# A change to a kernel

A Trainium2 kernel in Tile. Each change is traced through the code before it is run; then its result is given, and at the end why.

## The inputs

From the reference program:

~~~python
kernel_name = 'mk_prb_d2_jaxref_r8_3d2618'
~~~

The reference program's inputs, by name, type and shape:

~~~text
L0_attn_x: float32 [16, 512, 128]
L0_attn_wq_w: float32 [128, 128]
L0_attn_wk_w: float32 [128, 128]
L0_attn_wv_w: float32 [128, 128]
L0_attn_q_norm_w: float32 [128]
L0_attn_k_norm_w: float32 [128]
L0_attn_alpha_w: float32 [1, 8192]
L0_attn_theta_w: float32 [1, 8192]
L0_attn_eta_w: float32 [1, 8192]
L0_attn_mem_w0: float32 [256, 128]
L0_attn_mem_w1: float32 [128, 256]
L0_attn_mem_ln_w: float32 [128]
L0_ffn_conv_w: float32 [128, 128, 3]
L0_ffn_conv_b: float32 [128]
L0_ffn_wqkv: float32 [384, 128]
L0_ffn_bqkv: float32 [384]
L0_ffn_wo: float32 [128, 128]
L0_ffn_bo: float32 [128]
L0_ffn_ln1_g: float32 [128]
L0_ffn_ln1_b: float32 [128]
L0_ffn_gate_w: float32 [128, 8]
L0_ffn_gate_b: float32 [8]
L0_ffn_w1: float32 [8, 128, 512]
L0_ffn_b1: float32 [8, 512]
L0_ffn_w2: float32 [8, 512, 128]
L0_ffn_b2: float32 [8, 128]
L0_ffn_ln2_g: float32 [128]
L0_ffn_ln2_b: float32 [128]
L1_attn_Wqkv_w: float32 [384, 128]
L1_attn_Wqkv_b: float32 [384]
L1_attn_conv_w: float32 [128, 128, 3]
L1_attn_conv_b: float32 [128]
L1_attn_out_w: float32 [128, 128]
L1_attn_out_b: float32 [128]
L1_ffn_gate_weight: float32 [32, 128]
L1_ffn_gate_up_proj: float32 [32, 192, 128]
L1_ffn_down_proj: float32 [32, 128, 96]
~~~

## The kernel

This version passes the check below. Parts that the changes do not touch are left out, as marked.

~~~python
from contextlib import ExitStack
import numpy as np
import concourse.bass as bass
import concourse.tile as tile
from concourse import mybir
from concourse._compat import with_exitstack
F32 = mybir.dt.float32
I32 = mybir.dt.int32
FR = mybir.dt.float32r
BF = mybir.dt.bfloat16
AF = mybir.ActivationFunctionType
ALU = mybir.AluOpType
AX = mybir.AxisListType
P = 128
B, S, D = 16, 512, 128
N = B * S
TB = S // P
CHUNK = 64
NC = S // CHUNK
INTER = 256
HEADS, DH = 16, 8
NG = 4
# ... lines 23 to 25 left out
NTILE = N // P
BASE_LR = 0.01
SCALE = 1.0 / float(np.sqrt(DH))
BIG = 3.0e38
XW = D + EXP1
ROWSA = ["qn", "kn", "mln", "g1", "b1n", "bv0", "bo0"]
ROWSB = ["g2", "b2n", "bv1", "bo1"]
COLS = {"cb0": 0, "bq0": 1, "bk0": 2, "bq1": 3, "bk1": 4, "cb1": 5, "iota": 6, "fb": 7}
NCOLS = 7 + EXP0 * 4
CONST = {"ident": 128, "ones": 128}
CONST0 = {"selp": 128, "mjc": 64, "mc": 8, "w3": 192}
CONST1 = {"tri": 128, "caus": 128, "eoff": 32}
PA = {"wq": 128, "wk": 128, "wv": 128, "mem": 512, "w1T": 256}
PB = {"cw": 384, "wq": 128, "wk": 128, "wv": 128, "wo": 128}
PD = {"wq": 128, "wk": 128, "wv": 128, "cw": 384, "wo": 128, "gw": 32}
def offsets(table):
    out, at = {}, 0
    for name, width in table.items():
        out[name] = (at, at + width)
        at += width
    return out, at
class Pack:
    def __init__(self, t, table):
        self.t, (self.at, _) = t, offsets(table)
    def __call__(self, name):
        lo, hi = self.at[name]
        return self.t[:, lo:hi]
def bc(ap, axis, n):
    u = ap.unsqueeze(axis)
    shape = list(u.shape)
    shape[axis] = n
    return u.to_broadcast(shape)
@with_exitstack
def network(ctx: ExitStack, tc: tile.TileContext, a, out):
    nc = tc.nc
    PSUM = bass.MemoryType.PSUM
    const = ctx.enter_context(tc.tile_pool(name="const", bufs=1))
    dram = ctx.enter_context(tc.tile_pool(name="dram", bufs=1, space=bass.MemoryType.DRAM))
    sm = ctx.enter_context(tc.tile_pool(name="sm", bufs=4))
    acc = dram.tile([N + P, D], F32, name="acc")
    ao = dram.tile([B, P, TB, D], F32, name="ao")
    x1d = dram.tile([2, B, P, S], F32, name="x1d")
    xw = dram.tile([N, XW], F32, name="xw")
    xt = dram.tile([2, B, P, S], F32, name="xt")
    ctab = dram.tile([EXP1 * NTILE, P], F32, name="ctab")
    zrow = dram.tile([2, NH, S], F32, name="zrow")
    rowd = {n: [dram.tile([NT8, 2, 32, S], F32, name=f"{n}{i}") for i in range(3)] for n in ("rq", "rk", "r2")}
    tops = [dram.tile([16, S], F32, name=f"top{i}") for i in range(4)]
    acc_b = acc[0:N, :].rearrange("(b t p) d -> b p t d", t=TB, p=P)
    xw_b = xw.rearrange("(b t p) d -> b p t d", t=TB, p=P)
    ctab_v = ctab.rearrange("(e i) n -> e i n", i=NTILE)
    x_b = a["x"].rearrange("b (t p) d -> b p t d", p=P)
    out_b = out.rearrange("b (t p) d -> b p t d", p=P)
    def load(pool, name, shape):
        t = pool.tile(shape, F32, bufs=1, name="sb_" + name)
        nc.sync.dma_start(t, a[name])
        return t
    def load_rows(pool, name, names):
        t = pool.tile([P, len(names) * D], F32, bufs=1, name="sb_" + name)
        nc.sync.dma_start(t, a[name].partition_broadcast(P))
        return {n: t[:, i * D : (i + 1) * D] for i, n in enumerate(names)}
    C = Pack(load(const, "const", [P, sum(CONST.values())]), CONST)
    ident, ones = C("ident"), C("ones")
    cols = load(const, "cols", [P, NCOLS])
    gw0 = load(const, "gw0", [P, EXP0])
    eb2 = load(const, "eb2", [EXP0, D])
    nhalf = const.tile([P, 8], F32, name="nhalf")
    nc.gpsimd.memset(nhalf, -0.5)
    phalf = const.tile([P, 1], F32, name="phalf")
    nc.gpsimd.memset(phalf, 0.5)
    totT = const.tile([EXP1, NTILE], F32, name="totT")
    row = load_rows(const, "rowsC", ["gb"])
    def col(name, i=0):
        k = COLS[name] + i
        return cols[:, k : k + 1]
    pools, done = {}, set()
    def after(*marks):
        while not all(m in done for m in marks):
            yield
    def work(name):
        return pools["ps"].tile([P, 512], F32, tag="work", bufs=pools["work"], name=name)
    def toks(ap):
        return ap.rearrange("p (t d) -> p t d", d=P)
    def flat(ap):
        return ap.rearrange("p t d -> p (t d)")
    def mm(o, lhsT, rhs, start=True, stop=True):
        nc.tensor.matmul(o, lhsT=lhsT, rhs=rhs, start=start, stop=stop)
    def rsqrt(dst, src, scale, eps, n):
        t = sm.tile([P, n], F32, tag="rs_t", name="rs_t")
        nc.gpsimd.tensor_scalar(t, src, scale, eps, ALU.mult, ALU.add)
        nc.gpsimd.tensor_tensor(dst, t, nhalf[:, :n], ALU.pow)
    def moments(src, out):
        st = sm.tile([P, TB, 6], F32, tag="ln_st", name="ln_st")
        mv = sm.tile([P, TB, 2], F32, tag="ln_mv", name="ln_mv")
        rs = sm.tile([P, TB], F32, tag="ln_rs", name="ln_rs")
        for t in range(TB):
            nc.vector.bn_stats(st[:, t, :], src[:, t, :])
            nc.vector.bn_aggr(mv[:, t, :], st[:, t, :])
            if t == 1:
                yield
        rsqrt(rs, mv[:, :, 1], 1.0, 1e-5, TB)
        out.append((mv, rs))
        yield
    def layernorm(dst, src, gain=None, shift=None):
        got = []
        yield from moments(src, got)
        mv, rs = got[0]
        for t in range(TB):
            nc.gpsimd.tensor_scalar(
                dst[:, t, :], src[:, t, :], mv[:, t, 0:1], rs[:, t : t + 1], ALU.subtract, ALU.mult
            )
            if t % 2 == 1:
                yield
        if gain is not None:
            nc.gpsimd.tensor_tensor(dst, dst, bc(gain, 1, TB), ALU.mult)
            yield
            nc.gpsimd.tensor_tensor(dst, dst, bc(shift, 1, TB), ALU.add)
            yield
    def turn4(src, name="tp"):
        tp = work(name)
        for t in range(4):
            nc.tensor.transpose(tp[:, t * P : (t + 1) * P], src(t), ident)
        return tp
    def transpose_tokens(dst, src):
        nc.scalar.copy(dst, turn4(lambda t: src[:, t, :]))
    def rms_rows(dst, y, n, pool):
        ss = sm.tile([P, n], F32, tag="ss", name="ss")
        for t in range(n):
            sq = pool.tile([P, D], F32, tag="junk", name="sq")
            nc.scalar.activation(sq, y[:, t, :], AF.Square, accum_out=ss[:, t : t + 1])
        rsqrt(dst, ss, 1.0 / D, 1e-6, n)
    def idle(n):
        for _ in range(n):
            yield
    class Turns:
        def __init__(self, stages):
            self.stages, self.live, self.turn = stages, [], 0
        def run(self, until=None):
            while (self.stages or self.live) and (until is None or not until()):
                self.live += [x[1:] for x in self.stages if x[0] <= self.turn]
                self.stages = [x for x in self.stages if x[0] > self.turn]
                self.live.sort(key=lambda x: x[0])
                self.live = [x for x in self.live if next(x[1], StopIteration) is not StopIteration]
                self.turn += 1
    def padded_values(pool, i):
        vp = pool.tile([P, TB, HEADS, 32], F32, bufs=1, name=f"vp{i}")
        nc.gpsimd.memset(vp, 0.0)
        for j in range(2):
            nc.gpsimd.memset(
                vp.rearrange("p t (b j) x -> p (t b) j x", j=2)[:, :, j, 16 * j + DH : 16 * j + DH + 1], 1.0
            )
        return vp
    def key_rows(pool, i):
        kx = pool.tile([P, NH, S], FR, bufs=1, name=f"kx{i}")
        nc.gpsimd.memset(kx.bitcast(F32), 1.0)
        return kx
    def split_rows(att, p, bias, order, dst):
        hi = att.tile([P, S], FR, tag="hi", bufs=1, name="hi")
        lo = att.tile([P, S], FR, tag="lo", bufs=1, name="lo")
        nc.scalar.activation(hi, p, AF.Identity, bias=bias)
        yield
        nc.vector.scalar_tensor_tensor(lo, p, bias, hi.bitcast(F32), ALU.add, ALU.subtract)
        at = dst.rearrange("t r (d j) s -> j (t r d) s", j=4)
        for j in range(4):
            nc.sync.dma_start(at[j], (hi, lo)[order[j]].bitcast(F32))
        yield
    def project_values(w, bias, src, vp):
        pv = work("pv")
        for t in range(TB):
            mm(pv[:, t * P : (t + 1) * P], src[:, t * P : (t + 1) * P], w)
        yield
        v = vp.rearrange("p t (b j) x -> p t b j x", j=2)
        src = pv.rearrange("p (t b j x) -> p t b j x", t=TB, j=2, x=DH)
        b8 = bias.rearrange("p (b j x) -> p b j x", j=2, x=DH)
        for j in range(2):
            nc.vector.tensor_tensor(
                v[:, :, :, j, 16 * j : 16 * j + DH], src[:, :, :, j, :], bc(b8[:, :, j, :], 1, TB), ALU.add
            )
        yield
    def widths(causal):
        for i in range(TB):
            n = S if not causal else S - i * P
            per = {S: 1, 3 * P: 1, 2 * P: 2, P: 4}[n]
            for t in range(0, NH, per):
                yield i, n, per, t
    def rows_in(pool, kx, c, src_q, src_k):
        q = pool.tile([P, NH, S], FR, tag="qx", bufs=pools["qx"], name="qx")
        for r in range(2):
            for dst, src in ((q, src_q), (kx, src_k)):
                nc.sync.dma_start(
                    dst[64 * r : 64 * r + 32, :, :].bitcast(F32),
                    src[NH * c : NH * c + NH, r].rearrange("t x s -> x t s"),
                )
            nc.sync.dma_start(q[64 * r + 32 : 64 * r + 34, :, :].bitcast(F32), zrow)
        return q
    ntop = [0]
    def largest(att, q, k, causal):
        nm = att.tile([P, TB, 2, NH], F32, tag="nm", name="nm")
        for i, n, per, t in widths(causal):
            qt = TB - 1 - i
            s = pools["ps"].tile([P, 2, 512], F32, tag="p1", bufs=pools["p1"], name="s1")
            sv = s[:, :, 0 : per * n].rearrange("p r (i n) -> p r i n", i=per)
            for u in range(per):
                for r in range(2):
                    rr = slice(64 * r, 64 * r + 34)
                    mm(sv[:, r, u, :], q[rr, t + u, qt * P : (qt + 1) * P], k[rr, t + u, :n])
            if causal:
                for r in range(2):
                    dg = sv[:, r, :, n - P : n]
                    nc.vector.tensor_tensor(dg, dg, bc(row["caus"], 1, per), ALU.add)
            nc.vector.tensor_reduce(nm[:, qt, :, t : t + per], sv, AX.X, ALU.max, negate=True)
            yield
        mp = att.tile([P, TB, 2, 2, NH], F32, tag="mp", name="mp")
        nc.vector.tensor_copy(mp[:, :, :, 0, :].bitcast(FR), nm)
        nc.vector.tensor_tensor(mp[:, :, :, 1, :].bitcast(FR), nm, mp[:, :, :, 0, :], ALU.subtract)
        yield
        tp = work("tpm")[0:16, :]
        for t in range(TB):
            nc.tensor.transpose(tp[:, t * P : (t + 1) * P], mp[:, t].rearrange("p r i x -> p (r i x)"), ident)
        m = att.tile([16, S], FR, tag="m", bufs=1, name="m")
        nc.scalar.copy(m, tp)
        at = tops[ntop[0] % 4]
        ntop[0] += 1
        nc.sync.dma_start(at, m.bitcast(F32))
        for r in range(2):
            nc.sync.dma_start(
                q[64 * r + 32 : 64 * r + 34, :, :].bitcast(F32),
                at[8 * r : 8 * r + 8, :].rearrange("(i t) s -> i t s", t=NH),
            )
        yield
    def weighted(att, q, k, vp, c, causal, cn):
        cnv = cn.rearrange("p t (a c j d) -> p (t a) c j d", c=2, j=2, d=DH)
        old, later = [], []
        pc = pools["ps"].tile([P, 512], F32, tag="ctx", bufs=1, name="pc")
        def values(heads):
            for kt, n, t, r, e in heads:
                g = 2 * (t % 2) + r
                j = t // 2
                mm(
                    pc[32 * g : 32 * g + 32, S - n :], vp[:, kt, 4 * g + 2 * c + j, :], e,
                    start=(kt == 0 and j == 0), stop=(kt == TB - 1 and j == 1),
                )
            if kt == TB - 1 and t == NH - 1:
                cs = att.tile([P, S], F32, tag="cs", bufs=1, name="cs")
                nc.scalar.copy(cs, pc)
                later.append(cs)
        def tail(n):
            for _ in range(n):
                if len(old) >= 4:
                    values([old.pop(0) for _ in range(4)])
        for kt, n, per, t in widths(causal):
            s = pools["ps"].tile([P, 2, 512], F32, tag="p2", bufs=pools["p2"], name="s2")
            sv = s[:, :, 0 : per * n].rearrange("p r (i n) -> p r i n", i=per)
            for u in range(per):
                for r in range(2):
                    rr = slice(64 * r, 64 * r + 34)
                    mm(sv[:, r, u, :], k[rr, t + u, kt * P : (kt + 1) * P], q[rr, t + u, S - n :])
            tail(2)
            e = att.tile([P, 2, 512], F32, tag="e", bufs=pools["e"], name="e")
            nc.scalar.activation(e[:, :, 0 : per * n], s[:, :, 0 : per * n], AF.Exp, scale=SCALE)
            ev = e[:, :, 0 : per * n].rearrange("p r (i n) -> p r i n", i=per)
            if causal:
                for r in range(2):
                    nc.gpsimd.affine_select(
                        out=ev[:, r, :, 0:P], in_=ev[:, r, :, 0:P], pattern=[[0, per], [1, P]],
                        compare_op=ALU.is_ge, fill=0.0, base=0, channel_multiplier=-1,
                    )
            for u in range(per):
                for r in range(2):
                    old.append((kt, n, t + u, r, ev[:, r, u, :]))
            yield
        while old:
            tail(1)
            yield
        cs = later[0]
        tp = turn4(lambda t: cs[:, t * P : (t + 1) * P], "tpc")
        yield
        tv = tp.rearrange("p (b j x) -> p b j x", j=2, x=16)
        rec = sm.tile([P, TB * NG, 2], F32, tag="rec", name="rec")
        nc.vector.reciprocal(rec, tv[:, :, :, DH])
        nc.vector.tensor_tensor(cnv[:, :, c], tv[:, :, :, 0:DH], bc(rec, 3, DH), ALU.mult)
        yield
    def conv(o, w, src):
        mm(o, w(1), src, stop=False)
        mm(o[:, 1:S], w(0), src[:, 0 : S - 1], start=False, stop=False)
        mm(o[:, 0 : S - 1], w(2), src[:, 1:S], start=False)
    def ffn(ff, b, slots):
        yield from after(("x1", b))
        ac = ff.tile([P, TB, D], F32, tag="x1", bufs=1, name="ac")
        nc.sync.dma_start(flat(ac), x1d[0, b])
        x1T = ff.tile([P, S], F32, tag="x1T", bufs=1, name="x1T")
        nc.sync.dma_start(x1T, x1d[1, b])
        w1, w2 = {}, {}
        def fetch1(e):
            w1[e] = ff.tile([P, DFF], F32, tag="ew1", bufs=2, name="ew1")
            nc.sync.dma_start(w1[e], a["ew1"][:, e, :])
        def fetch2(e):
            w2[e] = ff.tile([P, 4, D], F32, tag="ew2", bufs=2, name="ew2")
            nc.sync.dma_start(w2[e], a["ew2"][:, e])
        fetch1(0)
        fetch2(0)
        yield from idle(2)
        pr = sm.tile([P, TB, EXP0], F32, tag="pr", bufs=2, name="pr")
        prT = ff.tile([EXP0, S], F32, tag="prT", bufs=1, name="prT")
        def gate():
# ... lines 331 to 334 left out
            mx = sm.tile([P, TB], F32, tag="mx", name="mx")
            nc.vector.tensor_tensor(pr, pgt, bc(row["gb"][:, 0:EXP0], 1, TB), ALU.add)
            nc.vector.tensor_reduce(mx, pr, AX.X, ALU.max)
            nc.vector.tensor_tensor(pr, pr, bc(mx, 2, EXP0), ALU.subtract)
            yield
            nc.scalar.activation(pr, pr, AF.Exp)
            yield
            sp = sm.tile([P, TB], F32, tag="sp", name="sp")
# ... lines 343 to 347 left out
            for t in range(TB):
                nc.tensor.transpose(ptp[0:EXP0, t * P : (t + 1) * P], pr[:, t, :], ident)
            nc.scalar.copy(prT, ptp[0:EXP0, :])
            yield from idle(2)
            pb2 = toks(work("pb2"))
            for t in range(TB):
                mm(pb2[:, t, :], prT[:, t * P : (t + 1) * P], eb2)
            y = ff.tile([P, TB, D], F32, tag="y", bufs=2, name="y")
            nc.scalar.copy(flat(y), flat(pb2))
            nc.gpsimd.tensor_tensor(ac, ac, y, ALU.add)
            yield
        hs, pye = {}, [None]
        def first(i):
            e, f = divmod(i, 4)
            if e + 1 < EXP0 and f < 2:
                (fetch1, fetch2)[f](e + 1)
            ph = work("phe")
            mm(ph, w1[e][:, f * P : (f + 1) * P], x1T)
            hs[i] = ff.tile([P, S], F32, tag="hTe", bufs=3, name="hTe")
            nc.scalar.activation(hs[i], ph, AF.Relu, bias=col("fb", i))
        def second(i):
# ... lines 369 to 372 left out
            for t in range(TB):
                nc.tensor.matmul(
                    pye[0][:, t, :], lhsT=h[:, t * P : (t + 1) * P], rhs=w2[e][:, f, :],
                    start=(f == 0 and t == 0), stop=(f == 3), skip_group_check=True,
                )
            if f == 3:
                y = ff.tile([P, TB, D], F32, tag="y", bufs=2, name="y")
# ... lines 380 to 384 left out
        for i in range(1, n):
            units += [(first, i), (second, i - 1)]
        units.append((second, n - 1))
        gating, at = gate(), 0
        for turn in range(slots):
            while at < len(units) and at * slots < (turn + 1) * len(units):
                units[at][0](units[at][1])
                at += 1
# ... lines 393 to 395 left out
        nc.sync.dma_start(x1d[0, b], flat(ac))
        done.add(("ffn", b))
        yield
    ORDERED = {mybir.EngineType.PE}
    NT = B // 2
    stage = ExitStack()
    st = stage.enter_context(tc.tile_pool(name="state", bufs=1))
    A = Pack(load(st, "pa", [P, sum(PA.values())]), PA)
    row.update(load_rows(st, "rowsA", ROWSA))
    for n in ("wq", "wk", "wv"):
        nc.scalar.mul(A(n), A(n), 0.5)
    th = st.tile([P, NT, NC], F32, name="th")
    gates = st.tile([P, 2, NC], F32, name="gates")
    beta = st.tile([P, NC], F32, name="beta")
# ... lines 410 to 414 left out
    surp = st.tile([P, 2 * INTER], F32, name="surp")
    nc.gpsimd.memset(surp, 0.0)
    sln = st.tile([P, D], F32, name="sln")
    nc.gpsimd.memset(sln, 0.0)
    def logistic(ap):
        nc.vector.tensor_scalar(ap, ap, 0.5, 0.5, ALU.mult, ALU.add)
    with tc.tile_pool(name="p0", bufs=3) as p0, tc.tile_pool(name="p01", bufs=1) as p01, \
            tc.tile_pool(name="ps0", bufs=2, space=PSUM) as ps0:
        pools.update(ps=ps0, work=4)
        zero = p01.tile([P, D], F32, name="zero")
        nc.gpsimd.memset(zero, 0.0)
# ... lines 426 to 428 left out
        xnT = p01.tile([P, N], F32, name="xnT")
        for b in range(B):
            xb = p0.tile([P, TB, D], F32, tag="xb", name="xb")
            nc.sync.dma_start(xb, x_b[b])
            xn = p0.tile([P, TB, D], F32, tag="xn", name="xn")
            got = []
            for _ in moments(xb, got):
                pass
            (mv, rs), = got
            for t in range(TB):
                nc.vector.tensor_scalar(
# ... lines 440 to 448 left out
        g3 = p01.tile([P, 3], F32, name="g3")
        nc.vector.tensor_copy(g3, pg[:, 0:3])
        gr = p01.tile([P, 80], F32, name="gr")
# ... lines 452 to 465 left out
    s1 = stage.enter_context(tc.tile_pool(name="scan", bufs=1))
    att = stage.enter_context(tc.tile_pool(name="attA", bufs=2))
    fa = stage.enter_context(tc.tile_pool(name="fa", bufs=2))
    ffa = stage.enter_context(tc.tile_pool(name="ffa", bufs=1))
    psA = stage.enter_context(tc.tile_pool(name="psA", bufs=2, space=PSUM))
    stage.enter_context(tc.manual_schedule(engines=ORDERED))
    pools.update(ps=psA, p1=1, p2=1, work=3, qx=3, e=3)
    Wt = Pack(load(fa, "pb", [P, sum(PB.values())]), PB)
    vps = [padded_values(fa, i) for i in range(2)]
    kxs = [key_rows(fa, i) for i in range(3)]
    def silu_half(dst, lhs, w):
        p = work("pj")
        for t in range(4):
            mm(p[:, t * D : (t + 1) * D], lhs(t), w)
        nc.scalar.activation(dst, p, AF.Tanh)
        yield
        nc.vector.scalar_tensor_tensor(dst, dst, 1.0, p, ALU.add, ALU.mult)
        yield
    def side(*parts):
        going, parts = [], list(parts)
        while parts or going:
            if parts:
                going.append(parts.pop(0))
            going = [g for g in going if next(g, StopIteration) is not StopIteration]
            yield
    def tokens_of(c):
        xc = s1.tile([P, B, CHUNK], F32, tag="gy", name="xc")
        nc.sync.dma_start(xc, xt[0].rearrange("b p (c t) -> c p b t", t=CHUNK)[c])
        return xc.rearrange("p b t -> p (b t)")
    def scan():
        xc = tokens_of(0)
        yield from idle(2)
        for c in range(NC):
            es = s1.tile([P, 2 * INTER + D], F32, tag="es", name="es")
            eb = s1.tile([P, 2 * INTER + D], F32, tag="eb", name="eb")
# ... lines 501 to 504 left out
            ln2 = sm.tile([P, D], F32, tag="ln2", bufs=2, name="ln2")
            nc.gpsimd.tensor_tensor(ln2, ln, ln, ALU.mult)
            k = s1.tile([P, NT, D], F32, tag="k", name="k")
            v = s1.tile([P, NT, D], F32, tag="v", name="v")
            def half(dst, w, q):
                return silu_half(
                    flat(dst[:, 4 * q : 4 * q + 4, :]),
                    lambda t: xc[:, (4 * q + t) * P : (4 * q + t + 1) * P], A(w),
                )
            yield from side(half(k, "wk", 0), half(k, "wk", 1), half(v, "wv", 0), half(v, "wv", 1))
            rk = sm.tile([P, NT], F32, tag="r_k", name="r_k")
# ... lines 516 to 521 left out
            kT = s1.tile([P, NT * P], F32, tag="kT", name="kT")
            for q in range(2):
                nc.scalar.copy(kT[:, q * S : (q + 1) * S], turn4(lambda t: k[:, 4 * q + t, :]))
                yield
            h = s1.tile([P, NT, INTER], F32, tag="h", name="h")
            ds = s1.tile([P, NT, INTER], F32, tag="ds", name="ds")
            def hidden(q):
# ... lines 529 to 532 left out
                sg = s1.tile([P, 2, INTER], F32, tag="sg", bufs=2, name="sg")
# ... lines 534 to 542 left out
            hT = s1.tile([P, 2, NT * P], F32, tag="hT", name="hT")
            for q in range(2):
                for i in range(2):
                    tp = turn4(lambda t: h[:, 4 * q + t, i * P : (i + 1) * P])
                    nc.scalar.copy(hT[:, i, q * S : (q + 1) * S], tp)
                    yield
            ry = sm.tile([P, NT], F32, tag="r_y", name="r_y")
            yh = s1.tile([P, NT, D], F32, tag="yh", name="yh")
            def read(q):
# ... lines 552 to 558 left out
                half = slice(4 * q, 4 * q + 4)
                nc.scalar.copy(yh[:, half, :], py)
                rms_rows(ry[:, half], yh[:, half, :], 4, s1)
                yield from idle(3)
# ... lines 563 to 565 left out
            gy = s1.tile([P, NT, D], F32, tag="gy", name="gy")
            nc.gpsimd.tensor_tensor(gy, yh, bc(ln, 1, NT), ALU.mult)
            nc.gpsimd.tensor_tensor(gy, gy, kv, ALU.add)
            g2 = s1.tile([P, 2, NT, D], F32, tag="hT", name="g2")
# ... lines 570 to 580 left out
            m = sm.tile([P, NT], F32, tag="m", name="m")
# ... lines 582 to 587 left out
            tr = sm.tile([P, NT], F32, tag="tr", name="tr")
# ... lines 589 to 594 left out
            dyT = s1.tile([P, NT * P], F32, tag="kT", name="dyT")
            for q in range(2):
                nc.scalar.copy(dyT[:, q * S : (q + 1) * S], turn4(lambda t: dy[:, 4 * q + t, :]))
                yield
            def back(q):
                pp = work("pdh").rearrange("p (t i) -> p t i", i=INTER)
                for t in range(2):
                    mm(pp[:, t, :], dyT[:, (2 * q + t) * P : (2 * q + t + 1) * P], w1)
                dq = ds[:, 2 * q : 2 * q + 2, :]
                yield
                nc.vector.tensor_tensor(dq, dq, pp, ALU.mult)
                yield
            yield from side(*[back(q) for q in range(4)])
            pgr = work("pgr")
            for q in range(4):
# ... lines 610 to 619 left out
            n2 = sm.tile([P, 2], F32, tag="n2", name="n2")
            junk = s1.tile([P, 2 * INTER], F32, tag="sg", bufs=2, name="junk")
            nc.scalar.activation(junk, pgr, AF.Square, accum_out=n2[:, 0:1])
            nc.scalar.activation(junk[:, 0:D], pln, AF.Square, accum_out=n2[:, 1:2])
            gsb = s1.tile([P, 2 * INTER + D], F32, tag="gsb", name="gsb")
            nc.scalar.copy(gsb[:, 0 : 2 * INTER], pgr)
            nc.scalar.copy(gsb[:, 2 * INTER :], pln)
            yield
            n1 = sm.tile([P, 1], F32, tag="n1", name="n1")
# ... lines 629 to 632 left out
            cl = sm.tile([P, 1], F32, tag="cl", name="cl")
            nc.scalar.copy(cl, pn)
            nc.gpsimd.tensor_tensor(cl, cl, phalf, ALU.pow)
            nc.gpsimd.tensor_scalar(cl, cl, 1e-6, None, ALU.add)
# ... lines 637 to 644 left out
            for i in range(2):
                nc.tensor.transpose(pw[:, i * P : (i + 1) * P], w1[:, i * P : (i + 1) * P], ident)
            nc.scalar.copy(w1T.rearrange("p i o -> p (i o)"), pw)
            yield
        live, b = [], 0
        while live or b < B:
            if b < B:
                live.append(readout(b))
                b += 1
            for _ in range(6):
                live = [g for g in live if next(g, StopIteration) is not StopIteration]
                yield
    def readout(b):
        xb = s1.tile([P, TB, D], F32, tag=("k", "v", "es")[b % 3], name="xb")
        nc.sync.dma_start(xb, x_b[b])
        xT = s1.tile([P, S], F32, tag=("hT", "kT")[b % 2], name="xTr")
        nc.sync.dma_start(xT, xt[0, b])
        yield from idle(2)
        q = s1.tile([P, TB, D], F32, tag=("yh", "eb", "gy")[b % 3], name="rq")
        yield from silu_half(flat(q), lambda t: xT[:, t * P : (t + 1) * P], A("wq"))
        rq = sm.tile([P, TB], F32, tag="r_q", name="r_q")
# ... lines 666 to 669 left out
        qT = s1.tile([P, S], F32, tag="sg", bufs=2, name="qT")
        transpose_tokens(qT, q)
        yield from idle(1)
        hT = s1.tile([P, 2, S], F32, tag=("h", "ds")[b % 2], name="hTq")
        def hidden(i):
            pp = work("ppq")
            mm(pp, w0T[:, i * P : (i + 1) * P], qT)
            nc.scalar.activation(hT[:, i, :], pp, AF.Tanh, scale=0.5)
            nc.scalar.activation(hT[:, i, :], hT[:, i, :], AF.Copy, scale=0.5, bias=0.5)
            yield
            nc.vector.tensor_tensor(hT[:, i, :], hT[:, i, :], pp, ALU.mult)
            yield
        yield from side(hidden(0), hidden(1))
        py = toks(work("pyq"))
# ... lines 684 to 686 left out
        ry = sm.tile([P, TB], F32, tag="r_yq", name="r_yq")
        y = s1.tile([P, TB, D], F32, tag="gsb", name="yq")
        nc.scalar.copy(y, py)
        rms_rows(ry, y, TB, s1)
        yield from idle(3)
# ... lines 692 to 697 left out
    live = {}
    def front0(b):
        z = live[b] = {"vp": vps[b % 2]}
        xT = fa.tile([P, S], F32, tag="st", bufs=2, name="xT")
        nc.sync.dma_start(xT, xt[0, b])
# ... lines 703 to 705 left out
        xcT = z["xcT"] = fa.tile([P, S], F32, tag="xcT", bufs=3, name="xcT")
# ... lines 707 to 713 left out
        yield from idle(6)
        yield from project_values(Wt("wv"), row["bv0"], xcT, z["vp"])
    def tops0(b, c):
        z = live[b]
        z["k", c] = kxs[(2 * b + c) % 3]
        z["q", c] = rows_in(att, z["k", c], c, z["rq"], z["rk"])
        yield from idle(3)
        yield from largest(att, z["q", c], z["k", c], False)
    def back0(b, c):
        z = live[b]
        if c == 0:
            z["cn"] = att.tile([P, TB, D], F32, tag="cn", name="cn")
        yield from weighted(att, z["q", c], z["k", c], z["vp"], c, False, z["cn"])
    def post0(b):
        z = live.pop(b)
        xcT, cn = z["xcT"], z["cn"]
        cT = fa.tile([P, S], F32, tag="st", bufs=2, name="cT")
# ... lines 731 to 737 left out
        x1 = fa.tile([P, TB, D], F32, tag="x1", bufs=1, name="x1")
# ... lines 739 to 744 left out
        x1T = fa.tile([P, S], F32, tag="st", bufs=2, name="x1T")
        transpose_tokens(x1T, x1)
        nc.sync.dma_start(x1d[1, b], x1T)
        done.add(("x1", b))
        yield
    TA, FA, EARLY = 32, 73, 6
    def early():
        for b in range(EARLY):
            yield from ffn(ffa, b, FA)
# ... lines 754 to 762 left out
    l1 = stage.enter_context(tc.tile_pool(name="l1", bufs=2))
    mw = stage.enter_context(tc.tile_pool(name="mow", bufs=1))
    psB = stage.enter_context(tc.tile_pool(name="psB", bufs=2, space=PSUM))
    stage.enter_context(tc.manual_schedule(engines=ORDERED))
    att = l1
    pools.update(ps=psB, p1=1, p2=1, work=3, qx=4, e=4)
    D1 = Pack(load(l1, "pd", [P, sum(PD.values())]), PD)
    C1 = Pack(load(l1, "const1", [P, sum(CONST1.values())]), CONST1)
    row.update(load_rows(l1, "rowsB", ROWSB), caus=C1("caus"), tri=C1("tri"))
    vps = [padded_values(l1, i) for i in range(3)]
    kxs = [key_rows(l1, i) for i in range(4)]
    experts = ExitStack()
    ff = experts.enter_context(tc.tile_pool(name="ff", bufs=2))
    def middle(b):
        yield from after(("ffn", b))
        ac = ff.tile([P, TB, D], F32, tag="am", name="am")
        nc.sync.dma_start(flat(ac), x1d[0, b])
        xa = ff.tile([P, TB, D], F32, tag="st", bufs=4, name="xa")
        nc.sync.dma_start(xa, acc_b[b])
        x2 = ff.tile([P, TB, D], F32, tag="st", bufs=4, name="x2")
        yield from idle(2)
        yield from layernorm(x2, ac, row["g2"], row["b2n"])
        nc.gpsimd.tensor_tensor(x2, x2, xa, ALU.add)
        nc.sync.dma_start(acc_b[b], x2)
        yield from idle(3)
        xwt = ff.tile([P, TB, XW], F32, tag="xwt", bufs=1, name="xwt")
        xn2 = xwt[:, :, 0:D]
        yield from layernorm(xn2, x2)
        yield from idle(3)
        xT = ff.tile([P, S], F32, tag="st", bufs=4, name="xT2")
        transpose_tokens(xT, xn2)
        nc.sync.dma_start(xt[1, b], xT)
        done.add(("x2", b))
        yield from idle(2)
        prl = work("prl")[:, 0 : TB * EXP1].rearrange("p (t e) -> p t e", e=EXP1)
# ... lines 798 to 800 left out
        lg = sm.tile([P, TB, EXP1], F32, tag="lg", name="lg")
        nc.vector.tensor_copy(lg, prl)
        t8 = sm.tile([P, TB, TOPK], F32, tag="t8", name="t8")
        lr = sm.tile([P, TB, EXP1], F32, tag="lr", name="lr")
        for t in range(TB):
            nc.vector.max(t8[:, t, :], lg[:, t, :])
            nc.vector.match_replace(lr[:, t, :], t8[:, t, :], lg[:, t, :], -BIG)
            if t == 1:
                yield
        yield
        nc.vector.tensor_tensor(lr, lr, lg, ALU.not_equal)
        nc.vector.tensor_tensor(lg, lg, bc(t8[:, :, 0], 2, EXP1), ALU.subtract)
        yield
        nc.scalar.activation(lg, lg, AF.Exp)
        pct = work("pct")[0:EXP1, :]
        for t in range(TB):
            mm(pct[:, t * P : (t + 1) * P], lr[:, t, :], row["tri"])
        ct = ff.tile([EXP1, TB, P], F32, tag="st", bufs=4, name="ct")
        nc.scalar.copy(ct.rearrange("e t n -> e (t n)"), pct)
        nc.sync.dma_start(ctab_v[:, b * TB : (b + 1) * TB, :], ct)
        yield
        nc.vector.tensor_tensor(lg, lg, lr, ALU.mult)
        sw = sm.tile([P, TB], F32, tag="sw", name="sw")
        nc.vector.tensor_reduce(sw, lg, AX.X, ALU.add)
        nc.vector.reciprocal(sw, sw)
        nc.vector.tensor_tensor(xwt[:, :, D:], lg, bc(sw, 2, EXP1), ALU.mult)
        nc.vector.tensor_copy(totT[:, b * TB : (b + 1) * TB], ct[:, :, P - 1])
        nc.sync.dma_start(xw_b[b], xwt)
        done.add(("xw", b))
        yield
    live = {}
    def front1(b):
        z = live[b] = {"vp": vps[b % 3]}
        xT = l1.tile([P, S], F32, tag="st", bufs=2, name="xT")
        nc.sync.dma_start(xT, xt[1, b])
        yield from idle(2)
        for n, order in (("q", (0, 0, 1, 1)), ("k", (0, 1, 0, 1))):
            pj = work("pj" + n)
            mm(pj, D1("w" + n), xT)
            z["r" + n] = rowd["r" + n][b % 3]
            yield from split_rows(l1, pj, col(f"b{n}1"), order, z["r" + n])
        yield from project_values(D1("wv"), row["bv1"], xT, z["vp"])
    nth = [0]
    def tops1(b, i, c):
        z = live[b]
        z["k", c] = kxs[nth[0] % 4]
        nth[0] += 1
        z["q", c] = rows_in(l1, z["k", c], c, z["rq" if i == 0 else "r2"], z["rk"])
        yield from idle(2)
        yield from largest(l1, z["q", c], z["k", c], True)
    def back1(b, i, c):
        z = live[b]
        if c == 0:
            z["cn"] = l1.tile([P, TB, D], F32, tag="cn", name="cn")
        yield from weighted(l1, z["q", c], z["k", c], z["vp"], c, True, z["cn"])
    def between(b):
        z = live[b]
        cT = l1.tile([P, S], F32, tag="st", bufs=2, name="cT")
        transpose_tokens(cT, z["cn"])
        yield from idle(2)
        pq = work("pq2")
        conv(pq, lambda j: D1("cw")[:, j * P : (j + 1) * P], cT)
        z["r2"] = rowd["r2"][b % 3]
        yield from split_rows(l1, pq, col("cb1"), (0, 0, 1, 1), z["r2"])
    def last(b):
        z = live.pop(b)
        cT = l1.tile([P, S], F32, tag="st", bufs=2, name="cT")
        transpose_tokens(cT, z["cn"])
        yield from idle(2)
        po = toks(work("po1"))
        for t in range(TB):
            mm(po[:, t, :], cT[:, t * P : (t + 1) * P], D1("wo"))
        yield
        xo = l1.tile([P, TB, D], F32, tag="st", bufs=2, name="xo")
        nc.vector.tensor_tensor(xo, po, bc(row["bo1"], 1, TB), ALU.add)
        nc.sync.dma_start(ao[b], xo)
        yield
    istar = mw.tile([P, EXP1], F32, name="istar")
    base = mw.tile([P, EXP1], F32, name="base")
    rowi = mw.tile([P, EXP1], I32, name="rowi")
    tok = mw.tile([P, EXP1], F32, name="tok")
    def moe(mo):
        memE = load(mo, "mske", [EXP1, EXP1])
        cur = totT
        s_ = 1
        while s_ < NTILE:
            nxt = mo.tile([EXP1, NTILE], F32, tag=f"cum{s_}", bufs=1, name=f"cum{s_}")
            nc.vector.tensor_copy(nxt[:, 0:s_], cur[:, 0:s_])
            nc.vector.tensor_tensor(nxt[:, s_:], cur[:, s_:], cur[:, : NTILE - s_], ALU.add)
            cur, s_ = nxt, 2 * s_
        per = 512 // NTILE
        for u in range(EXP1 // per):
            es = slice(u * per, (u + 1) * per)
            bd = mo.tile([EXP1, per, NTILE], F32, tag="bd", name="bd")
            nc.vector.tensor_tensor(bd, bc(cur, 1, per), bc(memE[:, es], 2, NTILE), ALU.mult)
            pt = work("pt")
            mm(pt, ones[0:EXP1, :], bd.rearrange("k e i -> k (e i)"))
            ptv = pt.rearrange("p (e i) -> p e i", i=NTILE)
            le = mo.tile([P, per, NTILE], F32, tag="le", name="le")
            nc.vector.tensor_scalar(le, ptv, col("iota"), None, ALU.is_le)
            nc.vector.tensor_reduce(istar[:, es], le, AX.X, ALU.add)
            nc.vector.tensor_tensor(le, le, ptv, ALU.mult)
            nc.vector.tensor_reduce(base[:, es], le, AX.X, ALU.max)
            yield
        nc.vector.tensor_scalar(base, base, -1.0, col("iota"), ALU.mult, ALU.add)
        rowf = mo.tile([P, EXP1], F32, tag="rowf", bufs=1, name="rowf")
# ... lines 907 to 909 left out
        def count(e):
            lt = mo.tile([P, P], F32, tag="lt", name="lt")
            nc.vector.tensor_scalar(
                lt, gts[e], base[:, e : e + 1], None, ALU.is_le, ALU.add, accum_out=tok[:, e : e + 1]
            )
        for e in range(EXP1):
            gt = mo.tile([P, P], F32, tag="gt", bufs=12, name="gt")
# ... lines 917 to 920 left out
            )
            gts.append(gt)
            if e >= 8:
                count(e - 8)
# ... lines 925 to 930 left out
        gidf = mo.tile([P, EXP1], F32, tag="gidf", bufs=1, name="gidf")
        nc.vector.tensor_scalar(gidf, tok, float(N - 1), None, ALU.min)
        gidx = mo.tile([P, EXP1], I32, tag="gidx", bufs=1, name="gidx")
        nc.vector.tensor_copy(gidx, gidf)
        inv = mo.tile([P, EXP1], F32, tag="inv", bufs=1, name="inv")
        nc.vector.tensor_scalar(inv, tok, float(N), col("iota"), ALU.is_ge, ALU.mult)
        nc.vector.scalar_tensor_tensor(inv, tok, float(N), inv, ALU.min, ALU.add)
        sidx = mo.tile([P, EXP1], I32, tag="sidx", bufs=1, name="sidx")
        nc.vector.tensor_copy(sidx, inv)
        yield
        def fetch(e2):
            es = slice(2 * e2, 2 * e2 + 2)
            gu = mo.tile([P, 2, 2 * FF1], F32, tag="gu", bufs=3, name="gu")
            nc.sync.dma_start(gu, a["gu"][:, es, :])
            dn = mo.tile([FF1, 2, D], F32, tag="dn", bufs=3, name="dn")
            nc.sync.dma_start(dn, a["dn"][:, es, :])
            xg = mo.tile([P, 2, XW], F32, tag="xg", bufs=3, name="xg")
# ... lines 948 to 955 left out
        def pair(e2, gu, dn, xg):
# ... lines 957 to 959 left out
            xgT = mo.tile([P, 2, P], F32, tag="xgT", name="xgT")
            nc.scalar.copy(xgT.rearrange("p i c -> p (i c)"), tp)
            yield
            pgu = work("pgu")[0:FF1, :].rearrange("p (u i c) -> p u i c", u=2, i=2)
# ... lines 964 to 966 left out
            pgs = mo.tile([FF1, 2, 2, P], F32, tag="pgs", name="pgs")
            he = mo.tile([FF1, 2, P], F32, tag="he", name="he")
            nc.scalar.activation(he, pgu[:, 0], AF.Tanh, scale=0.5)
            nc.scalar.copy(pgs, pgu)
            yield
            nc.vector.tensor_scalar(he, he, 0.5, 0.5, ALU.mult, ALU.add)
# ... lines 973 to 976 left out
            eo = mo.tile([P, 2, D], F32, tag="eo", name="eo")
            for i in range(2):
                e = 2 * e2 + i
                mm(peo[:, i, :], he[:, i, :], dn[:, i, :])
            yield
            for i in range(2):
                e = 2 * e2 + i
                nc.vector.tensor_scalar(eo[:, i, :], peo[:, i, :], xg[:, i, D + e : D + e + 1], None, ALU.mult)
            for i in range(2):
                e = 2 * e2 + i
                nc.gpsimd.indirect_dma_start(
                    out=acc, out_offset=bass.IndirectOffsetOnAxis(ap=sidx[:, e : e + 1], axis=0),
                    in_=eo[:, i, :], in_offset=None,
                    bounds_check=N + P - 1, oob_is_err=True, compute_op=ALU.add,
                )
            yield
        ahead = [fetch(0), fetch(1)]
        yield from idle(2)
        going = []
        for e2 in range(EXP1 // 2):
            going.append(pair(e2, *ahead.pop(0)))
            if e2 + 2 < EXP1 // 2:
                ahead.append(fetch(e2 + 2))
            for _ in range(3):
                going = [g for g in going if next(g, StopIteration) is not StopIteration]
                yield
        while going:
            going = [g for g in going if next(g, StopIteration) is not StopIteration]
            yield
    def total(mo, b):
        x1 = mo.tile([P, TB, D], F32, tag="fin", bufs=4, name="fin")
        nc.sync.dma_start(x1, acc_b[b])
        x2 = mo.tile([P, TB, D], F32, tag="fin", bufs=4, name="fin2")
        nc.sync.dma_start(x2, ao[b])
        yield
        nc.gpsimd.tensor_tensor(x1, x1, x2, ALU.add)
        nc.sync.dma_start(out_b[b], x1)
        yield
    TBB, FB, L1 = 44, 62, 20
    def late():
        for b in range(EARLY, B):
            yield from ffn(ff, b, FB)
    turns = Turns(
        [(0, 2, late())]
        + [(b * TBB, 4, middle(b)) for b in range(B)]
        + [(b * TBB + L1, 4, front1(b)) for b in range(B)]
        + [(b * TBB + L1 + 10 + 66 * i + 11 * c, 0, tops1(b, i, c)) for b in range(B) for i in range(2) for c in range(2)]
        + [(b * TBB + L1 + 31 + 66 * i + 11 * c, 1, back1(b, i, c)) for b in range(B) for i in range(2) for c in range(2)]
        + [(b * TBB + L1 + 59, 4, between(b)) for b in range(B)]
        + [(b * TBB + L1 + 125, 4, last(b)) for b in range(B)]
    )
    turns.run(until=lambda: ("xw", B - 1) in done)
    experts.close()
    with tc.tile_pool(name="mo", bufs=2) as mo:
        end = turns.turn + 90
        turns.stages.append((turns.turn, 3, moe(mo)))
        turns.stages += [(max(end + b, b * TBB + L1 + 131), 5, total(mo, b)) for b in range(B)]
        turns.run()
    stage.close()
def head_of(t, r):
    return 4 * (2 * (t % 2) + r) + 2 * (t // 4) + (t % 4) // 2
ORDER = [DH * head_of(t, r) + d for t in range(NT8) for r in range(2) for d in range(DH)]
def layouts(i):
    f = lambda n: np.asarray(i[n])
    g0 = lambda n: f("L0_attn_" + n)
    f0 = lambda n: f("L0_ffn_" + n)
    a1 = lambda n: f("L1_attn_" + n)
    r = {"x": g0("x")}
    p = np.arange(P)
    caus = np.where(p[None, :] > p[:, None], -1e30, 0.0)
    jc = np.arange(64)
    const = {
        "ident": np.eye(P),
        "ones": np.ones((P, P)),
        "tri": p[:, None] <= p[None, :],
        "selp": (p[:, None] // NC) % 2 == p[None, :] // CHUNK,
        "caus": caus,
        "mjc": (p[:, None] // NC // 2 == jc[None, :] // NC) & (p[:, None] % NC == jc[None, :] % NC),
        "mc": p[:, None] % NC == np.arange(NC)[None, :],
        "eoff": np.broadcast_to(np.arange(EXP1) * NTILE, (P, EXP1)),
    }
    r["mske"] = np.eye(EXP1, dtype=np.float32)
    gb = np.zeros(D, np.float32)
    gb[:EXP0] = f0("gate_b")
    rows = {
        "qn": g0("q_norm_w"), "kn": g0("k_norm_w"), "mln": g0("mem_ln_w"),
        "g1": f0("ln1_g"), "b1n": f0("ln1_b"), "g2": f0("ln2_g"), "b2n": f0("ln2_b"),
        "bv0": f0("bqkv")[2 * D :], "bo0": f0("bo"),
        "bv1": a1("Wqkv_b")[2 * D :], "bo1": a1("out_b"), "gb": gb,
    }
    r["rowsA"] = np.concatenate([rows[n] for n in ROWSA])
    r["rowsC"] = gb
    r["rowsB"] = np.concatenate([rows[n] for n in ROWSB])
    cols = [
        f0("conv_b")[:, None],
# ... lines 1072 to 1110 left out
def kernel(**inputs):
# ... lines 1112 to 1115 left out
    for name, v in layouts(inputs).items():
        arrays[f"in_{name}"] = v
        args[name] = nc.dram_tensor(
            f"in_{name}", v.shape, mybir.dt.from_np(v.dtype), kind="ExternalInput"
        ).ap()
    out = nc.dram_tensor("out_0", (B, S, D), F32, kind="ExternalOutput").ap()
# ... lines 1122 to 1126 left out
~~~

## The check

Each version is built for the chip and then run in the instruction-level simulator with its race detector on. The run must end, and the outputs must be finite and agree with the reference within bounds. A version can fail by a data race, a semaphore race, a deadlock, NaN or inf, wrong values, a read of memory that it has not written, or a refusal by the build. The simulator fills memory that was never written with NaN and refuses most reads of bytes that still belong to an earlier tile. Tile gives a tile its slot at its first write; tiles of one tag take their slots in the order in which the code first writes them, while other ready work may be reordered; a deadlock over slots is found when the kernel is built. The race detector takes semaphore waits and drains, with what follows from them, as order. Queue order serves between TensorE's matmuls and transposes, except in the row-tile case below; on another engine it does not order a compute instruction's write after an earlier compute instruction's read, whatever the distance. It also counts as data races, when nothing orders them, two engines on one PSUM bank and 32-partition quadrant, reads included; two matmuls from different row tiles of one tiling mode into one bank and quadrant; and two Pool instructions in which different Q7 cores both read or both write the same 16 partitions, the cores being counted from each operand's start partition. A wait on an engine's compute instruction covers its earlier compute instructions. Most reads of SBUF or PSUM bytes last written under another tensor's name are refused, padding included.

## Change 1, to the kernel above

~~~diff
--- before.py
+++ after.py
@@ -830,6 +830,7 @@
         yield
     live = {}
     def front1(b):
+        yield from after(("x2", b))
         z = live[b] = {"vp": vps[b % 3]}
         xT = l1.tile([P, S], F32, tag="st", bufs=2, name="xT")
         nc.sync.dma_start(xT, xt[1, b])
@@ -839,21 +840,31 @@
             mm(pj, D1("w" + n), xT)
             z["r" + n] = rowd["r" + n][b % 3]
             yield from split_rows(l1, pj, col(f"b{n}1"), order, z["r" + n])
+        done.add(("rows", b, 0))
+        yield from after(*[("back", b - 3, 1, 1)] * (b > 2))
         yield from project_values(D1("wv"), row["bv1"], xT, z["vp"])
+        done.add(("vals", b))
     nth = [0]
     def tops1(b, i, c):
+        yield from after(("rows", b, i))
+        n, nth[0] = nth[0], nth[0] + 1
+        yield from after(*[("used", n - 4)] * (n > 3))
         z = live[b]
-        z["k", c] = kxs[nth[0] % 4]
-        nth[0] += 1
+        z["k", c] = kxs[n % 4]
         z["q", c] = rows_in(l1, z["k", c], c, z["rq" if i == 0 else "r2"], z["rk"])
         yield from idle(2)
         yield from largest(l1, z["q", c], z["k", c], True)
+        z["n", i, c] = n
+        done.add(("tops", b, i, c))
     def back1(b, i, c):
+        yield from after(("tops", b, i, c), ("vals", b), *[("back", b, i, 0)] * c)
         z = live[b]
         if c == 0:
             z["cn"] = l1.tile([P, TB, D], F32, tag="cn", name="cn")
         yield from weighted(l1, z["q", c], z["k", c], z["vp"], c, True, z["cn"])
+        done.update((("back", b, i, c), ("used", z["n", i, c])))
     def between(b):
+        yield from after(("back", b, 0, 1))
         z = live[b]
         cT = l1.tile([P, S], F32, tag="st", bufs=2, name="cT")
         transpose_tokens(cT, z["cn"])
@@ -862,7 +873,9 @@
         conv(pq, lambda j: D1("cw")[:, j * P : (j + 1) * P], cT)
         z["r2"] = rowd["r2"][b % 3]
         yield from split_rows(l1, pq, col("cb1"), (0, 0, 1, 1), z["r2"])
+        done.add(("rows", b, 1))
     def last(b):
+        yield from after(("back", b, 1, 1))
         z = live.pop(b)
         cT = l1.tile([P, S], F32, tag="st", bufs=2, name="cT")
         transpose_tokens(cT, z["cn"])
@@ -874,6 +887,7 @@
         xo = l1.tile([P, TB, D], F32, tag="st", bufs=2, name="xo")
         nc.vector.tensor_tensor(xo, po, bc(row["bo1"], 1, TB), ALU.add)
         nc.sync.dma_start(ao[b], xo)
+        done.add(("ao", b))
         yield
     istar = mw.tile([P, EXP1], F32, name="istar")
     base = mw.tile([P, EXP1], F32, name="base")
@@ -1003,7 +1017,9 @@
         while going:
             going = [g for g in going if next(g, StopIteration) is not StopIteration]
             yield
+        done.add(("moe",))
     def total(mo, b):
+        yield from after(("moe",), ("ao", b))
         x1 = mo.tile([P, TB, D], F32, tag="fin", bufs=4, name="fin")
         nc.sync.dma_start(x1, acc_b[b])
         x2 = mo.tile([P, TB, D], F32, tag="fin", bufs=4, name="fin2")
@@ -1028,9 +1044,8 @@
     turns.run(until=lambda: ("xw", B - 1) in done)
     experts.close()
     with tc.tile_pool(name="mo", bufs=2) as mo:
-        end = turns.turn + 90
         turns.stages.append((turns.turn, 3, moe(mo)))
-        turns.stages += [(max(end + b, b * TBB + L1 + 131), 5, total(mo, b)) for b in range(B)]
+        turns.stages += [(turns.turn, 5, total(mo, b)) for b in range(B)]
         turns.run()
     stage.close()
 def head_of(t, r):
~~~

### Trace

1. Hunks in order.
- `front1`: a wait on `("x2", b)`, then marks `("rows", b, 0)` and `("vals", b)`, and a wait on `("back", b - 3, 1, 1)` before `vps[b % 3]` is rewritten.
- `tops1`: a wait on rows, a ticket `n`, a wait on `("used", n - 4)`, and `kxs[n % 4]`; it touches the four kx buffers and tag "qx" (4 slots).
- `back1`: waits on tops, on vals and, for c = 1, on `("back", b, i, 0)`. It touches tag "ctx" (1 PSUM slot), "p2" (1), "e" (4) and "cs" (1).
- `between`, `last`: waits on the second back; marks `("rows", b, 1)` and `("ao", b)`.
- `moe`, `total`: mark `("moe",)` and its wait.
- Stage list: `end` goes, and `total` starts at once behind its waits.
No new instruction, operand or tile appears. Only the turn in which generators issue their code can move.

2. Constants. `rows_in` takes `src[NH * c : NH * c + NH]` for c in 0, 1 out of NT8 rows. `ORDER` covers NT8·2·8 = 128 entries, so NT8 = 8 and NH = 4. This agrees with `mp`, where 2·2·NH must fill the 16 rows of `tpm`. Causal `widths` then yields 4 + 4 + 2 + 1 = 11 trips.

3. Do the new waits in `front1` hold anything? With T = 44b + 20 as its start, `middle(b)` starts at T-20 and spends 2 + 6 + 3 + 4 + 3 = 18 yields before `done.add(("x2", b))`, so the mark comes at T-2 when its FFN is done in time. For b = 0 and 1 that FFN belongs to `early()`. Part of that stage is left out, but the passing code already reads `xt[1, b]` at T with no wait, so its write must precede T. No delay results. `front1` sets rows at T+6 and vals at T+8.

4. `tops1`. It starts at s = T+10+11c+66i. Two idle yields, 11 trips and two more yields make 15, so its mark comes at s+15. The matching `back1` starts at s+21. This wait is already met.

5. `weighted`, by hand. Trips 1 to 8 append 2 heads each, trips 9 and 10 append 4, trip 11 appends 8. `tail` pops only when `len(old) >= 4`. After trip 1 old = 2; after trip 2 old = 4; in trip 3 `tail(2)` pops 4, and `values` issues the first matmul into `pc`. So a back starting at turn u first writes `pc` at u+2. After trip 11 old = 8, and two drain turns u+11 and u+12 pop the rest. The last `values` and `nc.scalar.copy(cs, pc)` come at u+12. The output transpose and `cnv` writes follow at u+13 and u+14, and the generator finishes at u+15.

6. Before the change the backs start 11 turns apart: one at u, the next at u+11, whose first `pc` write is at u+13. The previous one's last `pc` access is at u+12. The single "ctx" slot is thus handed over with one turn to spare.

7. After the change, `back1(b, 0, 1)` waits for `("back", b, 0, 0)`, which is added only when that generator finishes at u+15. Both have priority 1, and the older one stands first in the list, so the c = 1 back starts its body in that same turn, u+15 and not u+11. It is 4 turns late. Is the next pair also moved by 4? Its c = 0 back waits only for its own tops and vals, since `*[("back", b, i, 0)] * c` is empty for c = 0. So the question is whether it keeps its old turn.

8. First trips, with real turns. b = 0: T = 20. `back1(0,0,0)` runs from 51 and finishes at 66. `back1(0,0,1)`, planned for 62, runs from 66 to 81. `between(0)`, planned for 79, waits until 81 and sets rows for i = 1 at 85. `tops1(0,1,0)` is planned for 96, so it is on time.
b = 1: T = 64. `tops1(1,0,0)` starts at 74 (n = 2), `tops1(1,0,1)` at 85 (n = 3), and `tops1(0,1,0)` at 96 (n = 4, needing used 0, set at 66). The last one finishes at 111.
`back1(1,0,0)` starts at 95 and finishes at 110. `back1(1,0,1)`, planned for 106, starts at 110.
`back1(0,1,0)` is planned for 0 + 20 + 31 + 66 = 117; its tops mark came at 111 and vals(0) long before, and c = 0 adds no more. It starts at 117.

9. The overlap. `back1(1,0,1)` with u = 110 first writes its `pc` at 112 and has further `values` matmuls until 122, with the copy to `cs` also at 122. `back1(0,1,0)` with u = 117 issues its first `values` at 119. Both take `pc` from tag "ctx" with `bufs=1` in psB. At 119 the older `pc` still has its accumulating matmuls of turns 120, 121 and 122, and its copy, to come.

10. Can the scheduler move the older matmuls ahead? The loop runs under `tc.manual_schedule(engines=ORDERED)` with `ORDERED = {mybir.EngineType.PE}`, so TensorE keeps the order of the code. The matmul of turn 119 into the new `pc` needs the slot. The slot is released only after every accessor of the old `pc`, among them matmuls that stand behind it on TensorE. Each waits for the other: a cycle over slots, found when the kernel is built. Nothing in the new marks guards "ctx" between these two backs: `("used", n - 4)` looks four tickets back, while "ctx" allows only one.

11. A middle trip confirms it: with T for b, `back1(b,0,1)` starts at T+46 and uses `pc` until T+58, while `back1(b-1,1,0)` starts at T+53 and writes at T+55. The pattern repeats for each following b.

12. Remaining places. Used marks: a c = 1 back finishes 40 turns after its tops start and the ticket four later comes at 44, so kx and qx reuse holds. `last(b)` waits from T+125 to T+127 and pops `live[b]` after `z["n", i, c]` was read. In the passes over `after`, no mark depends on itself: rows, tops, back, between and the next tops form a chain. `total` reads `acc_b` after all of `moe` is issued and `ao` after `last`, which tightens the earlier order.

13. Weighing. The Python waits all end, and the kx, qx, row and value buffers stay covered. The one fault is certain on every schedule: delaying the c = 1 back by four turns without delaying the next pair makes two contexts live in a one-slot tag on the ordered TensorE queue. The forecast is a slot deadlock at the build, first at the pair of `back1(1,0,1)` and `back1(0,1,0)`.

Verdict before the run: it deadlocks (chance of passing: 4 in 100).

### Result

The version deadlocked.

~~~text
DeadlockException: Deadlock detected!
Tile x1T_17092 (needed by I-17093, InstDMACopy from kernel.py::317) is waiting for a slot of tag 'x1T' (without tag= or offset=, a tile's tag is its name) of pool 'ff' (bufs=1); all of that tag's slots are held by x1T_15481.
Tile ac_17090 (needed by I-17091, InstDMACopy from kernel.py::315) is waiting for a slot of tag 'x1' of pool 'ff' (bufs=1); all of that tag's slots are held by ac_15479.
Tile qx_17012 (needed by I-17013, InstDMACopy from kernel.py::215) is waiting for a slot of tag 'qx' (without tag= or offset=, a tile's tag is its name) of pool 'l1' (bufs=4); all of that tag's slots are held by qx_15877, qx_16064, qx_16365, qx_16676.
Tile ew1_17094 (needed by I-17095, InstDMACopy from kernel.py::321) is waiting for a slot of tag 'ew1' (without tag= or offset=, a tile's tag is its name) of pool 'ff' (bufs=2); all of that tag's slots are held by ew1_16321, ew1_16547.
Tile ew2_17096 (needed by I-17097, InstDMACopy from kernel.py::324) is waiting for a slot of tag 'ew2' (without tag= or offset=, a tile's tag is its name) of pool 'ff' (bufs=2); all of that tag's slots are held by ew2_16378, ew2_16610.
Tile pc_16656 (needed by I-16735, InstMatmult from kernel.py::112) is waiting for a slot of tag 'ctx' of pool 'psB' (bufs=1); all of that tag's slots are held by pc_16454.
Tile am_21042 (needed by I-21043, InstDMACopy from kernel.py::779) is waiting for a slot of tag 'am' (without tag= or offset=, a tile's tag is its name) of pool 'ff' (bufs=2); all of that tag's slots are held by am_18430, am_19746.
If the tiles on a line above must be live at the same time, raise bufs= for their tag or give some of them another tag.
  line 1137, in kernel: with tile.TileContext(nc) as tc:
~~~

## Trying a fix

Steps 7, 9 and 10 found this: `pc_16656`, needed by I-16735, waits for the one "ctx" slot held by `pc_16454`; the x1T, ac, ew1, ew2, qx and am lines likely follow. Backs need handover in ticket order once the trips end, not at u+15.

~~~diff
--- before.py
+++ after.py
@@ -254,5 +254,5 @@
             )
         yield
-    def weighted(att, q, k, vp, c, causal, cn):
+    def weighted(att, q, k, vp, c, causal, cn, mark=None):
         cnv = cn.rearrange("p t (a c j d) -> p (t a) c j d", c=2, j=2, d=DH)
         old, later = [], []
@@ -295,4 +295,5 @@
                     old.append((kt, n, t + u, r, ev[:, r, u, :]))
             yield
+        done.add(mark)
         while old:
             tail(1)
@@ -858,9 +859,11 @@
         done.add(("tops", b, i, c))
     def back1(b, i, c):
-        yield from after(("tops", b, i, c), ("vals", b), *[("back", b, i, 0)] * c)
+        yield from after(("tops", b, i, c), ("vals", b))
         z = live[b]
+        n = z["n", i, c]
+        yield from after(*[("trips", n - 1)] * (n > 0))
         if c == 0:
             z["cn"] = l1.tile([P, TB, D], F32, tag="cn", name="cn")
-        yield from weighted(l1, z["q", c], z["k", c], z["vp"], c, True, z["cn"])
+        yield from weighted(l1, z["q", c], z["k", c], z["vp"], c, True, z["cn"], ("trips", n))
         done.update((("back", b, i, c), ("used", z["n", i, c])))
     def between(b):
~~~

The older back marks its trips at u+11 and stands first in the list, so the next starts that same turn and writes `pc` at u+13, after the copy at u+12. Backs return to 11 turns apart, and tickets guard every pair. Tickets follow the planned back order, so no circular wait is expected. The remaining risk is `total`: many start together on four "fin" slots, but neither Pool nor the DMA queue is held to code order. Chance of passing: 88 in 100.

The patched version passed the check.

The pass confirms that the single "ctx" slot was the fault; the patched version was not run on a chip. The patch cures it: the c = 1 back still follows its c = 0 back, by ticket, but only until that back's trips end, so the overlap of the drain stays. It gives up the full wait. `back0` passes no mark and holds no wait, so its handover in `weighted` still rests on its turns, which are set in lines left out.

## Why change 1 failed

Where the next tile of a one-slot tag is first written on an ordered engine, that engine's accesses to the older tile must stand before that write in the code, and no other access to the older tile may wait for an instruction behind it. Tile gives the slot at that write, by the check's terms, and frees it after the last accessor; `ORDERED` keeps TensorE in code order. Before the change only fixed turns kept this: backs 11 apart put a first `pc` write at u+13, after the last access at u+12.

On a chip. The build stops while the instructions are being ordered, so no program exists and nothing reaches a chip.

The trace in hindsight. The forecast was right, and by the real cause. Step 7 decided it, with steps 8 to 10: the added wait moves the c = 1 back and leaves the next pair on its turn. The counts of step 5 and the middle trip of step 11 hold when recounted. Step 12's claim that qx reuse holds agrees with the pass, as the patched version leaves the qx waits alone. Step 3 rested partly on left-out lines of the stage that runs `early()`, without bearing on the verdict. No second fault showed.

To carry over. When waits are added to generators issued by fixed turns, recount every tag whose live tiles were kept within its slots only by those turns: a wait that delays one user without delaying the next can put a first write on an ordered engine ahead of the accesses that would free its slot.
